# Distance broadcast in the first edge pass rebuilt: bf16 parts split at setup, a three-row matmul into PSUM, and the banks, tiles and semaphores around it

A Trainium2 kernel in raw Bass, reviewed for correctness before it was run.

## The reference

~~~python
import numpy as np
import jax
import jax.numpy as jnp
def _softmax(x, axis=-1):
    return jax.nn.softmax(x, axis=axis)
def _gelu(x):
    return jax.nn.gelu(x, approximate=True)
def _silu(x):
    return jax.nn.silu(x)
def _sigmoid(x):
    return jax.nn.sigmoid(x)
def _layernorm(x, axis=-1, eps=1e-05):
    m = jnp.mean(x, axis=axis, keepdims=True)
    v = jnp.var(x, axis=axis, keepdims=True)
    return (x - m) / jnp.sqrt(v + eps)
def _scatter_add(tgt, idx, src, axis=0):
    return tgt.at[idx].add(src)
def _segment_sum(src, seg, n):
    return jax.ops.segment_sum(src, seg, n)
kernel_name = 'mk_gnn_preln_d2_gnn_r8_683596'
def setup_inputs(seed: int=0):
    np.random.seed(seed)
    _w = jnp.asarray
    def _rec_inputs():
        import jax
        import jax.numpy as jnp
        _gk = jax.random.key(seed)
        x = -0.0003713 + 1 * jax.random.normal(jax.random.fold_in(_gk, 1), (12500, 128), jnp.float32)
        _s = jax.random.randint(jax.random.fold_in(_gk, 2), (100000,), 0, 12500, jnp.int32)
        _d = jax.random.randint(jax.random.fold_in(_gk, 3), (100000,), 0, 12500, jnp.int32)
        _loop = jnp.arange(12500, dtype=jnp.int32)
        src = jnp.concatenate([_s, _d, _loop])
        dst = jnp.concatenate([_d, _s, _loop])
        _o = jnp.argsort(dst, stable=True)
        src = src[_o]
        dst = dst[_o]
        edge_attr_128 = 9.41057e-06 + 1 * jax.random.normal(jax.random.fold_in(_gk, 12), (212500, 128), jnp.float32)
        edge_weight = jax.random.uniform(jax.random.fold_in(_gk, 14), (212500,), jnp.float32, 0.0, 0.999998)
        return (x, src, dst, edge_attr_128, edge_weight)
    x, src, dst, edge_attr_128, edge_weight = _rec_inputs()
    def _L0_gnn_setup():
        import jax, jax.numpy as jnp
        import numpy as np
        N = 12500
        E = 200000
        D = 128
        key = jax.random.key(seed)
        ks = jax.random.split(key, 8)
        x = jax.random.normal(ks[0], (N, D), dtype=jnp.float32)
        edge_index = jax.random.randint(ks[1], (2, E), 0, N, dtype=jnp.int32)
        edge_attr = jax.random.normal(ks[2], (E, D), dtype=jnp.float32)
        eps = jnp.zeros((), dtype=jnp.float32)
        s = 1.0 / np.sqrt(D)
        W1 = jax.random.uniform(ks[3], (D, D), jnp.float32, -s, s)
        b1 = jax.random.uniform(ks[4], (D,), jnp.float32, -s, s)
        W2 = jax.random.uniform(ks[5], (D, D), jnp.float32, -s, s)
        b2 = jax.random.uniform(ks[6], (D,), jnp.float32, -s, s)
        return {'x': x, 'edge_index': edge_index, 'edge_attr': edge_attr, 'eps': eps, 'W1': W1, 'b1': b1, 'W2': W2, 'b2': b2}
    _L0_gnn_all = _L0_gnn_setup()
    _L0_gnn_in = {k: v for k, v in _L0_gnn_all.items() if k in ('eps', 'W1', 'b1', 'W2', 'b2')}
    del _L0_gnn_all
    def _L1_gnn_setup():
        import jax, jax.numpy as jnp
        import numpy as np
        N_NODES = 3750
        DEGREE = 16
        N_EDGES = N_NODES * DEGREE
        F = 128
        F_OUT = 128
        ONSET = 0.8
        CUTOFF = 1.0
        def _ssp(x):
            return jax.nn.softplus(x) - jnp.log(2.0).astype(x.dtype)
        def _smooth_cutoff(d):
            t = (d - ONSET) / (CUTOFF - ONSET)
            ramp = 0.5 * (jnp.cos(jnp.float32(np.pi) * t) + 1.0)
            return jnp.where(d < ONSET, 1.0, jnp.where(d > CUTOFF, 0.0, ramp))
        key = jax.random.key(seed)
        ks = jax.random.split(key, 10)
        h = jax.random.normal(ks[0], (N_NODES, F), dtype=jnp.float32)
        edge_feat = jax.random.normal(ks[1], (N_EDGES, F), dtype=jnp.float32)
        dist = jax.random.uniform(ks[2], (N_EDGES,), dtype=jnp.float32)
        src = jax.random.randint(ks[3], (N_EDGES,), 0, N_NODES, dtype=jnp.int32)
        dst = jnp.repeat(jnp.arange(N_NODES, dtype=jnp.int32), DEGREE)
        s = 1.0 / np.sqrt(F)
        W1 = jax.random.normal(ks[4], (F, F), dtype=jnp.float32) * s
        b1 = jnp.zeros((F,), dtype=jnp.float32)
        W2 = jax.random.normal(ks[5], (F, F), dtype=jnp.float32) * s
        b2 = jnp.zeros((F,), dtype=jnp.float32)
        W3 = jax.random.normal(ks[6], (F, F_OUT), dtype=jnp.float32) * s
        b3 = jnp.zeros((F_OUT,), dtype=jnp.float32)
        return {'h': h, 'edge_feat': edge_feat, 'dist': dist, 'src': src, 'dst': dst, 'W1': W1, 'b1': b1, 'W2': W2, 'b2': b2, 'W3': W3, 'b3': b3}
    _L1_gnn_all = _L1_gnn_setup()
    _L1_gnn_in = {k: v for k, v in _L1_gnn_all.items() if k in ('W1', 'b1', 'W2', 'b2', 'W3', 'b3')}
    del _L1_gnn_all
    return {'x': x, 'src': src, 'dst': dst, 'edge_attr_128': edge_attr_128, 'edge_weight': edge_weight, 'L0_gnn_eps': _L0_gnn_in['eps'], 'L0_gnn_W1': _L0_gnn_in['W1'], 'L0_gnn_b1': _L0_gnn_in['b1'], 'L0_gnn_W2': _L0_gnn_in['W2'], 'L0_gnn_b2': _L0_gnn_in['b2'], 'L1_gnn_W1': _L1_gnn_in['W1'], 'L1_gnn_b1': _L1_gnn_in['b1'], 'L1_gnn_W2': _L1_gnn_in['W2'], 'L1_gnn_b2': _L1_gnn_in['b2'], 'L1_gnn_W3': _L1_gnn_in['W3'], 'L1_gnn_b3': _L1_gnn_in['b3']}
def reference(x, src, dst, edge_attr_128, edge_weight, L0_gnn_eps, L0_gnn_W1, L0_gnn_b1, L0_gnn_W2, L0_gnn_b2, L1_gnn_W1, L1_gnn_b1, L1_gnn_W2, L1_gnn_b2, L1_gnn_W3, L1_gnn_b3):
    import jax
    import jax.numpy as jnp
    def _L0_gnn_ref(x, edge_index, edge_attr, eps, W1, b1, W2, b2):
        import jax, jax.numpy as jnp
        import numpy as np
        N = 12500
        E = 200000
        D = 128
        src = edge_index[0]
        dst = edge_index[1]
        msg = jax.nn.relu(x[src] + edge_attr)
        aggr = jax.ops.segment_sum(msg, dst, num_segments=N)
        z = (1.0 + eps) * x + aggr
        h = jax.nn.relu(z @ W1 + b1)
        return h @ W2 + b2
    def _L1_gnn_ref(h, edge_feat, dist, src, dst, W1, b1, W2, b2, W3, b3):
        import jax, jax.numpy as jnp
        import numpy as np
        N_NODES = 3750
        DEGREE = 16
        N_EDGES = N_NODES * DEGREE
        F = 128
        F_OUT = 128
        ONSET = 0.8
        CUTOFF = 1.0
        def _ssp(x):
            return jax.nn.softplus(x) - jnp.log(2.0).astype(x.dtype)
        def _smooth_cutoff(d):
            t = (d - ONSET) / (CUTOFF - ONSET)
            ramp = 0.5 * (jnp.cos(jnp.float32(np.pi) * t) + 1.0)
            return jnp.where(d < ONSET, 1.0, jnp.where(d > CUTOFF, 0.0, ramp))
        N, Fdim = h.shape
        gamma = jnp.float32(Fdim)
        muk = jnp.linspace(0.0, 1.0, Fdim, dtype=jnp.float32)
        bf = jnp.exp(-gamma * (dist[:, None] - muk) ** 2)
        bf = _ssp(bf @ W1 + b1)
        bf = _ssp(bf @ W2 + b2)
        cut = _smooth_cutoff(dist)[:, None]
        msg = h[src] * edge_feat * bf * cut
        node_h = jax.ops.segment_prod(msg, dst, num_segments=N)
        return _ssp(node_h @ W3 + b3)
    edge_index = jnp.stack([src, dst])
    h = jnp.maximum(_layernorm(x, axis=-1), 0.0)
    x = x + _L0_gnn_ref(h, edge_index, edge_attr_128, L0_gnn_eps, L0_gnn_W1, L0_gnn_b1, L0_gnn_W2, L0_gnn_b2)
    h = jnp.maximum(_layernorm(x, axis=-1), 0.0)
    x = x + _L1_gnn_ref(h, edge_attr_128, edge_weight, src, dst, L1_gnn_W1, L1_gnn_b1, L1_gnn_W2, L1_gnn_b2, L1_gnn_W3, L1_gnn_b3)
    return x
_drawn_inputs = setup_inputs
def setup_inputs(seed=0):
    import zlib
    import numpy as np
    out = dict(_drawn_inputs(seed))
    spreads = {'L1_gnn_b1': (0.0, 0.8), 'L1_gnn_b2': (0.0, 0.8), 'L1_gnn_b3': (0.0, 0.523)}
    factors = {'edge_weight': 8.0,
     'L0_gnn_b1': 8.0,
     'L0_gnn_b2': 3.525,
     'L1_gnn_W1': 8.0,
     'L1_gnn_W2': 8.0,
     'L1_gnn_W3': 8.0}
    for name, (base, spread) in spreads.items():
        noise = np.random.default_rng([zlib.crc32(name.encode()), seed]).standard_normal(out[name].shape)
        drawn = base * np.exp(spread * noise) if base else spread * noise
        out[name] = jnp.asarray(drawn.astype(out[name].dtype))
    for name, factor in factors.items():
        out[name] = (out[name] * factor).astype(out[name].dtype)
    return out
~~~

## The kernel before

This version passed the check below.

Parts that the change does not touch are left out, as marked.

~~~python
from contextlib import ExitStack
import numpy as np
import concourse.bass as bass
from concourse import mybir
F32 = mybir.dt.float32
BF16 = mybir.dt.bfloat16
I32 = mybir.dt.int32
ALU = mybir.AluOpType
ACT = mybir.ActivationFunctionType
AX_X = mybir.AxisListType.X
P = 128
T = 4
B = P * T
UNROLL = 4
LN2 = float(np.log(2.0))
LN_EPS = 1e-5
EXP_CAP = 2.0 ** 60
Z_CAP = 40.0
GAMMA = 128.0
ONSET, CUTOFF = 0.8, 1.0
EXP_LN_TABLES = 6
def fills(b, slot, ring, per):
    return per // ring * (b - slot) + per
def wait(engine, semaphore, count):
    if not isinstance(count, int) or count > 0:
        engine.wait_ge(semaphore, count)
def landed(n, slot, ring, per=16):
    return per * len(range(slot, n, ring))
def pipeline(engine, n, tail, step):
    head, whole = 2 * UNROLL, n - n % UNROLL
    for s in range(min(head, whole)):
        step(s, s % UNROLL)
    if head < whole:
        with engine.Fori(head // UNROLL, whole // UNROLL) as turn:
            for u in range(UNROLL):
                step(turn * UNROLL + u, u)
    for s in range(whole, n + tail):
        step(s, s % UNROLL)
def program(nc, x_rows, x_cols, src_t, dst_t, prev_t, next_t, dst_rows, base, dist_t, dist_rows,
            edge, mu, ident_in, iota_in, eps, W01, b01, W02, b02, W11, b11, W12, b12, W13, b13, out):
    NG = x_rows.shape[0]
    NB = edge.shape[0]
    NN = NG * B
    AW = NN + P + 1
    NC = NB * T
    CH = NC // T
    assert NB % UNROLL == 0 and CH <= B
    h0_dram = nc.dram_tensor("h0", (NN, P), F32, kind="Internal").ap()
    h1_dram = nc.dram_tensor("h1", (NN, P), F32, kind="Internal").ap()
    x1_dram = nc.dram_tensor("x1_cols", (NG, P, B), F32, kind="Internal").ap()
    filt_dram = nc.dram_tensor("filtered_edges", (NB, P, B), F32, kind="Internal").ap()
    with ExitStack() as ctx:
        def sb(name, shape, dt=F32):
            return ctx.enter_context(nc.sbuf_tensor(name, shape, dt))
        def sem(name):
            return ctx.enter_context(nc.semaphore(name))
        def sems(name, n):
            return [sem(f"{name}{i}") for i in range(n)]
        bank = [ctx.enter_context(nc.psum_tensor(f"bank{i}", [P, B], F32)) for i in range(8)]
        ident = sb("ident", [P, P])
        iota = sb("iota", [P, B])
        ones = sb("ones", [P, P])
        ones_bf = sb("ones_bf", [P, P], BF16)
        neg_mu = sb("neg_mu", [P, 1])
        one_eps = sb("one_eps", [P, 1])
        half_pi = sb("half_pi", [P, 1])
        ln_eps = sb("ln_eps", [P, 1])
        w01, w02, w11, w12, w13 = (sb(n, [P, P]) for n in ("w01", "w02", "w11", "w12", "w13"))
        c01, c02, c11, c12, c13 = (sb(n, [P, 1]) for n in ("c01", "c02", "c11", "c12", "c13"))
        c11m, c12m, c13m = (sb(n, [P, 1]) for n in ("c11m", "c12m", "c13m"))
        place = sb("place", [P, NB, T])
        end_place = sb("end_place", [P, NB, T])
        cut_start = sb("cut_start", [P, NC])
        cut_rest = sb("cut_rest", [P, NC])
        code = sb("code", [1, NB], I32)
        acc = sb("acc", [P, AW])
        ga = [sb(f"gathered{i}", [P, B]) for i in range(4)]
        eb = [sb(f"edges{i}", [P, B]) for i in range(4)]
        mb = [sb(f"message{i}", [P, B]) for i in range(2)]
        hot = [sb(f"hot{i}", [P, B]) for i in range(2)]
        db = [sb(f"dist{i}", [P, B]) for i in range(2)]
        bf = [sb(f"basis{i}", [P, B]) for i in range(2)]
        pair = [sb(f"logs{i}", [P, 2 * B]) for i in range(2)]
        y1, y2 = [t[:, 0:B] for t in pair], [t[:, B:2 * B] for t in pair]
        a1 = [sb(f"hidden{i}", [P, B]) for i in range(2)]
        fo = [sb(f"filtered{i}", [P, B]) for i in range(2)]
        rest_rows, start_rows = mb, db
        rest, start = bf + y1, a1 + y2
        group = y1 + y2
        scan, scan_rows = fo, [sb(f"scan_rows{i}", [P, B]) for i in range(2)]
        win = [sb(f"window{i}", [P, P]) for i in range(2)]
        idx = [sb(f"idx{i}", [P, T], I32) for i in range(4)]
        stats = [sb(f"stats{i}", [P, T, 6]) for i in range(2)]
        mv = [sb(f"mean_var{i}", [P, T, 2]) for i in range(4)]
        rstd = [sb(f"rstd{i}", [P, T]) for i in range(4)]
        newton = [sb(f"newton{i}", [P, T]) for i in range(4)]
        shift = [sb(f"shift{i}", [P, T]) for i in range(4)]
        dst_i = sb("dst_i", [P, NC], I32)
        prev_i = sb("prev_i", [P, NC], I32)
# ... lines 100 to 102 left out
        bad_n = sb("bad_n", [1, NB])
        first_in = sem("first_in")
        const_in = sem("const_in")
        ends_set = sem("ends_set")
        setup_v = sem("setup_v")
        clamped = sem("clamped")
        cos_done = sem("cos_done")
        bad_ready = sem("bad_ready")
        bad_sum = sem("bad_sum")
        bad_read = sem("bad_read")
        bias_ready = sem("bias_ready")
        codes_ready = sem("codes_ready")
        cuts_ready = sem("cuts_ready")
        xa_in, xb_in, xc_in = sems("xa_in", 4), sems("xb_in", 4), sems("xc_in", 4)
        a_mv, a_rstd, a_shift, a_norm, a_turned, a_acc, a_log, a_newton = (sem("a_" + n) for n in (
            "mv", "rstd", "shift", "norm", "turned", "acc", "log", "newton"))
        b_hid, b_relu, b_mlp, b_x1, b_turned, b_mv, b_rstd, b_shift, b_norm, b_log, b_newton = (
            sem("b_" + n) for n in (
                "hid", "relu", "mlp", "x1", "turned", "mv", "rstd", "shift", "norm", "log", "newton"))
        c_z, c_cap, c_exp, c_log, c_ssp, c_sum = (sem("c_" + n) for n in (
            "z", "cap", "exp", "log", "ssp", "sum"))
        h0_out, h1_out = (sems(n, 2) for n in ("h0_out", "h1_out"))
        x1_out, out_out = (sems(n, 4) for n in ("x1_out", "out_out"))
        acc_ones = sem("acc_ones")
        gathers_due, edge_loops = sem("gathers_due"), sem("edge_loops")
        idx0_in, e_in = sems("idx0_in", 4), sems("e_in", 4)
        dist_in, g0_in, filt_out = sems("dist_in", 2), sems("g0_in", 4), sems("filt_out", 2)
        added, hot0, relu0, turned0, win0, acc0 = (sem(n) for n in (
            "added", "hot0", "relu0", "turned0", "win0", "acc0"))
        squared, basis = sem("squared"), sem("basis")
        z1_done, z2_done, exp_pair, cap_pair, log_pair, ssp1, ssp2 = (sem(n) for n in (
            "z1_done", "z2_done", "exp_pair", "cap_pair", "log_pair", "ssp1", "ssp2"))
        e_turned, filtered = sem("e_turned"), sem("filtered")
        idx1_in, f_in, g1_in = (sems(n, 4) for n in ("idx1_in", "f_in", "g1_in"))
        masked, h_turned, start_done, rest_done, scanned = (sem(n) for n in (
            "masked", "h_turned", "start_done", "rest_done", "scanned"))
        scan_turned, scan_copied, hot1, win1, no_end, acc1 = (sem(n) for n in (
            "scan_turned", "scan_copied", "hot1", "win1", "no_end", "acc1"))
        block = ctx.enter_context(nc.Block())
        first_consts = [(ident[:], ident_in), (one_eps[:], eps)]
        consts = [
            (dist_e[:], dist_t), (iota[:], iota_in), (neg_mu[:], mu),
            (w01[:], W01), (w02[:], W02), (w11[:], W11), (w12[:], W12), (w13[:], W13),
            (c01[:], b01), (c02[:], b02), (c11[:], b11), (c12[:], b12), (c13[:], b13),
# ... lines 147 to 149 left out
        FIRST, CONSTS = 16 * len(first_consts), 16 * len(consts)
# ... lines 151 to 161 left out
        def _(sp):
            def norm_x(s, u):
                if isinstance(s, int) and s == 1:
                    for tile, dram in first_consts:
                        sp.dma_start(tile, dram).then_inc(first_in, 16)
                if live(s, 0, NG):
                    wait(sp, a_norm, s - 3)
                    sp.dma_start(ga[u][:], x_rows[bass.ds(s, 1)].rearrange("a p c -> (a p) c")).then_inc(xa_in[u], 16)
                if live(s, 3, NG):
                    j, k = s - 3, (u - 3) % 2
                    wait(sp, a_norm, j + 1)
                    sp.dma_start(h0_dram[bass.ds(j * B, B), :].rearrange("(p t) f -> p (t f)", t=T),
                                 mb[k][:]).then_inc(h0_out[k], 16)
            pipeline(sp, NG, 3, norm_x)
            def edges_0(s, u):
                if live(s, 0, NB):
                    wait(sp, g0_in[u], fills(s, u, 4, 64) - 64)
                    sp.dma_start(idx[u][:], src_t[bass.ds(s, 1)].rearrange("a p t -> (a p) t")).then_inc(idx0_in[u], 16)
                if live(s, 1, NB):
                    b, k = s - 1, (u - 1) % 2
                    wait(sp, squared, b - 1)
                    sp.dma_start(db[k][:], dist_rows[bass.ds(b, 1), :].to_broadcast([P, B])).then_inc(dist_in[k], 16)
                if live(s, 2, NB):
                    b, r = s - 2, (u - 2) % 4
                    wait(sp, added, b - 3)
                    wait(sp, e_turned, b - 3)
                    sp.dma_start(eb[r][:], edge[bass.ds(b, 1)].rearrange("a p c -> (a p) c")).then_inc(e_in[r], 16)
                if live(s, 6, NB):
                    b, k = s - 6, u % 2
                    wait(sp, filtered, b + 1)
                    sp.dma_start(filt_dram[bass.ds(b, 1)].rearrange("a p c -> (a p) c"), fo[k][:]).then_inc(filt_out[k], 16)
            pipeline(sp, NB, 6, edges_0)
            def mlp_0(s, u):
                if live(s, 0, NG):
                    wait(sp, b_x1, s - 3)
                    sp.dma_start(eb[u][:], x_cols[bass.ds(s, 1)].rearrange("a p c -> (a p) c")).then_inc(xb_in[u], 16)
                if live(s, 4, NG):
                    j = s - 4
                    wait(sp, b_x1, j + 1)
                    sp.dma_start(x1_dram[bass.ds(j, 1)].rearrange("a p c -> (a p) c"), group[u][:]).then_inc(x1_out[u], 16)
                if live(s, 7, NG):
                    j, k = s - 7, (u - 7) % 2
                    wait(sp, b_norm, j + 1)
                    sp.dma_start(h1_dram[bass.ds(j * B, B), :].rearrange("(p t) f -> p (t f)", t=T),
                                 mb[k][:]).then_inc(h1_out[k], 16)
            sp.wait_ge(e_turned, NB)
            pipeline(sp, NG, 7, mlp_0)
            for k in range(2):
                sp.wait_ge(filt_out[k], 16 * NB // 2)
            def edges_1(s, u):
                if live(s, 0, NB):
                    r = u
                    wait(sp, g1_in[r], fills(s, r, 4, 64) - 64)
                    sp.dma_start(idx[r][:], src_t[bass.ds(s, 1)].rearrange("a p t -> (a p) t")).then_inc(idx1_in[r], 16)
                    wait(sp, rest_done, s - 3)
                    sp.dma_start(eb[r][:], filt_dram[bass.ds(s, 1)].rearrange("a p c -> (a p) c")).then_inc(f_in[r], 16)
            sp.wait_ge(b_x1, NG)
            pipeline(sp, NB, 0, edges_1)
            def last(s, u):
                if live(s, 0, NG):
                    wait(sp, c_sum, s - 3)
                    sp.dma_start(eb[u][:], x1_dram[bass.ds(s, 1)].rearrange("a p c -> (a p) c")).then_inc(xc_in[u], 16)
                if live(s, 2, NG):
                    j, r = s - 2, (u - 2) % 4
                    wait(sp, c_sum, j + 1)
                    sp.dma_start(out[bass.ds(j, 1)].rearrange("a p c -> (a p) c"), ga[r][:]).then_inc(out_out[r], 16)
            sp.wait_ge(rest_done, NB)
            for r in range(4):
# ... lines 230 to 234 left out
            for r in range(4):
                sp.wait_ge(out_out[r], landed(NG, r, 4))
        @block.gpsimd
        def _(pool):
            def gather_0(s, u):
                wait(pool, idx0_in[u], fills(s, u, 4, 16))
                wait(pool, added, s - 3)
                pool.sem_inc(gathers_due, 1)
                for t in range(T):
                    pool.indirect_dma_start(
                        out=ga[u][:, t * P:(t + 1) * P], out_offset=None, in_=h0_dram,
                        in_offset=bass.IndirectOffsetOnAxis(ap=idx[u][:, t:t + 1], axis=0)).then_inc(g0_in[u], 16)
            for tile, dram in consts:
                pool.dma_start(tile, dram).then_inc(const_in, 16)
            pool.wait_ge(a_norm, NG)
            for k in range(2):
                pool.wait_ge(h0_out[k], landed(NG, k, 2))
            pipeline(pool, NB, 0, gather_0)
            def gather_1(s, u):
                wait(pool, idx1_in[u], fills(s, u, 4, 16))
                wait(pool, masked, s - 3)
                pool.sem_inc(gathers_due, 1)
                for t in range(T):
                    pool.indirect_dma_start(
                        out=ga[u][:, t * P:(t + 1) * P], out_offset=None, in_=h1_dram,
                        in_offset=bass.IndirectOffsetOnAxis(ap=idx[u][:, t:t + 1], axis=0)).then_inc(g1_in[u], 16)
            pool.wait_ge(b_hid, NG)
            nc.gpsimd.memset(acc[:], 1.0).then_inc(acc_ones, 1)
            for k in range(2):
                pool.wait_ge(h1_out[k], landed(NG, k, 2))
            pipeline(pool, NB, 0, gather_1)
            def add_x1(s, u):
                wait(pool, c_ssp, s + 1)
                wait(pool, xc_in[u], fills(s, u, 4, 16))
                wait(pool, out_out[u], fills(s, u, 4, 16) - 16)
                nc.gpsimd.tensor_tensor(ga[u][:], group[u][:], eb[u][:], ALU.add).then_inc(c_sum, 1)
            pool.wait_ge(masked, NB)
            pipeline(pool, NG, 0, add_x1)
        @block.scalar
        def _(act):
# ... lines 275 to 280 left out
            def near_rstd(r, log_done, rstd_done, j):
                nc.scalar.activation(rstd[r][:], mv[r][:, :, 1], ACT.Ln, bias=ln_eps[:]).then_inc(log_done, 1)
                wait(act, log_done, j + 1)
                nc.scalar.activation(rstd[r][:], rstd[r][:], ACT.Exp, scale=-0.5).then_inc(rstd_done, 1)
# ... lines 285 to 289 left out
            def norm_a(s, u):
                if live(s, 2, NG):
                    j, k = s - 2, u % 2
                    wait(act, a_shift, j + 1)
                    wait(act, h0_out[k], fills(j, k, 2, 16) - 16)
                    wait(act, a_turned, j - 1)
                    norm(k, (u - 2) % 4, ga[(u - 2) % 4]).then_inc(a_norm, 1)
# ... lines 297 to 299 left out
            pipeline(act, NG, 2, norm_a)
            def edges_0(s, u):
                if live(s, 2, NB + 2):
                    wait(act, cap_pair, s - 1)
                    z = logs(s, 2, u % 2)
                    nc.scalar.activation(z, z, ACT.Ln, bias=0.5, scale=0.5).then_inc(log_pair, 1)
                if live(s, 2, NB):
                    b, k = s - 2, u % 2
                    wait(act, added, b + 1)
                    nc.scalar.activation(mb[k][:], mb[k][:], ACT.Relu).then_inc(relu0, 1)
                if live(s, 0, NB):
                    k = u % 2
                    wait(act, dist_in[k], fills(s, k, 2, 16))
                    wait(act, z1_done, s - 1)
                    nc.scalar.activation(bf[k][:], db[k][:], ACT.Square, bias=neg_mu[:]).then_inc(squared, 1)
                if live(s, 1, NB):
                    b, k = s - 1, (u - 1) % 2
                    wait(act, z1_done, b + 1)
                    wait(act, ssp1, b - 1)
                    done = nc.scalar.activation(y1[k][:], bank[k][:], ACT.Exp, bias=c11[:])
                    if not live(s, 3, NB):
                        done.then_inc(exp_pair, 1)
                if live(s, 3, NB):
                    b, k = s - 3, (u - 3) % 2
                    wait(act, z2_done, b + 1)
                    wait(act, ssp2, b - 1)
                    nc.scalar.activation(y2[k][:], bank[2 + k][:], ACT.Exp, bias=c12[:]).then_inc(exp_pair, 1)
                if live(s, 0, NB):
                    k = u % 2
                    wait(act, squared, s + 1)
                    nc.scalar.activation(bf[k][:], bf[k][:], ACT.Exp, scale=-GAMMA).then_inc(basis, 1)
            act.wait_ge(bias_ready, 1)
            act.wait_ge(a_turned, NG)
# ... lines 333 to 335 left out
            def mlp_0(s, u):
                if live(s, 0, NG):
                    wait(act, b_hid, s + 1)
                    wait(act, b_mlp, s - 1)
                    nc.scalar.activation(bf[u % 2][:], bank[u % 2][:], ACT.Relu, bias=c01[:]).then_inc(b_relu, 1)
                if live(s, 4, NG):
                    j, k = s - 4, u % 2
                    wait(act, b_shift, j + 1)
                    wait(act, h1_out[k], fills(j, k, 2, 16) - 16)
                    norm(k, u, bank[4 + u]).then_inc(b_norm, 1)
                if live(s, 2, NG):
# ... lines 347 to 351 left out
            act.wait_ge(clamped, 1)
            nc.scalar.activation(cut_rest[:], cut_rest[:], ACT.Sin, bias=half_pi[:], scale=-float(np.pi)).then_inc(cos_done, 1)
            exp_ln_tables()
            def edges_1(s, u):
                if live(s, 4, NB):
                    b, k = s - 4, u % 2
                    wait(act, win1, b + 1)
                    wait(act, acc1, b - 1)
                    nc.scalar.activation(win[k][:], bank[6 + k][:, P:2 * P], ACT.Copy, bias=1.0, scale=-1.0).then_inc(no_end, 1)
                if live(s, 3, NB):
                    b, k = s - 3, (u - 3) % 2
# ... lines 363 to 365 left out
                if live(s, 0, NB):
                    k = u % 2
                    wait(act, g1_in[u], fills(s, u, 4, 64))
                    wait(act, h_turned, s - 1)
                    for t in range(T):
# ... lines 371 to 373 left out
                        last = nc.scalar.activation(rest_rows[k][:, t * P:(t + 1) * P], ga[u][:, t * P:(t + 1) * P], ACT.Copy,
                                                    scale=cut_rest[:, bass.ds(s * T + t, 1)])
                    last.then_inc(masked, 1)
            act.wait_ge(b_norm, NG)
            for k in range(2):
                act.wait_ge(h1_out[k], landed(NG, k, 2))
            pipeline(act, NB, 4, edges_1)
            def last(s, u):
                wait(act, c_cap, s + 1)
                nc.scalar.activation(group[u][:], group[u][:], ACT.Exp).then_inc(c_exp, 1)
                wait(act, c_exp, s + 1)
                nc.scalar.activation(group[u][:], group[u][:], ACT.Ln, bias=0.5, scale=0.5).then_inc(c_log, 1)
            pipeline(act, NG, 0, last)
        @block.tensor
        def _(pe):
            def turn(out_bank, tile_of):
                for t in range(T):
                    last = nc.tensor.transpose(out_bank[:, t * P:(t + 1) * P], tile_of(t), ident[:])
                return last
            def turn_a(s, u):
                k = u % 2
                wait(pe, a_norm, s + 1)
                wait(pe, a_acc, s - 3)
                turn(bank[u], lambda t: mb[k][:, t * P:(t + 1) * P]).then_inc(a_turned, 1)
            pe.wait_ge(first_in, FIRST)
            pipeline(pe, NG, 0, turn_a)
            pe.wait_ge(bad_ready, 1)
            bad = cut_start
            for c in range(T):
                last = nc.tensor.matmul(bank[4 + c][0:1, 0:CH], ones[:, 0:1], bad[:, c * CH:(c + 1) * CH],
                                        start=True, stop=True)
            last.then_inc(bad_sum, 1)
            def edges_0(s, u):
                if live(s, 1, NB):
                    b, k = s - 1, (u - 1) % 2
                    wait(pe, basis, b + 1)
                    wait(pe, ssp1, b - 1)
                    nc.tensor.matmul(bank[k][:], w11[:], bf[k][:], start=True, stop=True).then_inc(z1_done, 1)
                if live(s, 3, NB):
                    b, k = s - 3, (u - 3) % 2
                    wait(pe, ssp1, b + 1)
                    wait(pe, ssp2, b - 1)
                    nc.tensor.matmul(bank[2 + k][:], w12[:], a1[k][:], start=True, stop=True).then_inc(z2_done, 1)
                if live(s, 4, NB):
                    b, r = s - 4, u % 4
                    wait(pe, e_in[r], fills(b, r, 4, 16))
                    wait(pe, filtered, b)
                    turn(bank[4], lambda t: eb[r][:, t * P:(t + 1) * P]).then_inc(e_turned, 1)
                if live(s, 2, NB):
                    b, k = s - 2, u % 2
                    wait(pe, relu0, b + 1)
                    wait(pe, acc0, b)
                    turn(bank[5], lambda t: mb[k][:, t * P:(t + 1) * P])
                    wait(pe, hot0, b + 1)
                    for t in range(T):
                        last = nc.tensor.matmul(bank[6 + k][:, 0:P], mb[k][:, t * P:(t + 1) * P],
                                                hot[k][:, t * P:(t + 1) * P], start=(t == 0), stop=(t == T - 1))
                    last.then_inc(win0, 1)
            pe.wait_ge(bad_read, 1)
            pe.wait_ge(a_acc, NG)
            pipeline(pe, NB, 4, edges_0)
            def mlp_0(s, u):
                if live(s, 0, NG):
                    k = u % 2
                    wait(pe, b_relu, s - 1)
                    nc.tensor.matmul(bank[k][:], w01[:], acc[:, bass.ds(s * B + 1, B)], start=True, stop=True).then_inc(b_hid, 1)
                if live(s, 1, NG):
                    j, k = s - 1, (u - 1) % 2
                    wait(pe, b_relu, j + 1)
                    wait(pe, b_x1, j - 1)
                    nc.tensor.matmul(bank[2 + k][:], w02[:], bf[k][:], start=True, stop=True).then_inc(b_mlp, 1)
                if live(s, 2, NG):
                    j, r = s - 2, (u - 2) % 4
# ... lines 447 to 452 left out
            def edges_1(s, u):
                if live(s, 1, NB):
# ... lines 455 to 457 left out
                    turn(bank[k], lambda t: start_rows[k][:, t * P:(t + 1) * P])
                    turn(bank[2 + k], lambda t: rest_rows[k][:, t * P:(t + 1) * P]).then_inc(h_turned, 1)
                if live(s, 2, NB):
                    b, k = s - 2, u % 2
# ... lines 462 to 464 left out
                if live(s, 3, NB):
# ... lines 466 to 473 left out
                    for t in range(T):
                        last = nc.tensor.matmul(bank[6 + k][:, P:2 * P], ones_bf[:], halves[:, t, :, 1],
                                                start=(t == 0), stop=(t == T - 1))
                    last.then_inc(win1, 1)
            pe.wait_ge(b_norm, NG)
            pipeline(pe, NB, 3, edges_1)
            def last_product(s, u):
                wait(pe, c_ssp, s - 3)
                nc.tensor.matmul(bank[u][:], w13[:], acc[:, bass.ds(s * B + 1, B)], start=True, stop=True).then_inc(c_z, 1)
            pe.wait_ge(acc1, NB)
            pipeline(pe, NG, 0, last_product)
        @block.vector
        def _(dve):
# ... lines 487 to 491 left out
            V = nc.vector
# ... lines 493 to 500 left out
            def moments(j, k, r, group, mv_done, old_j, old_r, newton_done, shift_done):
                q, y = newton[old_r][:], rstd[old_r][:]
                for t in range(T):
                    if live(j, 0, NG):
                        V.bn_stats(stats[k][:, t, :], group[:, t * P:(t + 1) * P])
                    if live(old_j, 0, NG):
                        if t == 0:
                            V.scalar_tensor_tensor(q, mv[old_r][:, :, 1], LN_EPS, y, ALU.add, ALU.mult).then_inc(newton_done, 1)
                        else:
                            wait(dve, newton_done, old_j * 4 + t)
                        if t == 1:
                            V.tensor_tensor(q, q, y, ALU.mult).then_inc(newton_done, 1)
                        if t == 2:
                            V.tensor_scalar(q, q, -0.5, 1.5, ALU.mult, ALU.add).then_inc(newton_done, 1)
                        if t == 3:
                            V.tensor_tensor(y, y, q, ALU.mult).then_inc(newton_done, 1)
                if live(j, 0, NG):
                    dve.drain()
                    for t in range(T):
                        last = V.bn_aggr(mv[r][:, t, :], stats[k][:, t, :])
                    last.then_inc(mv_done, 1)
                if live(old_j, 0, NG):
                    wait(dve, newton_done, old_j * 4 + 4)
                    V.scalar_tensor_tensor(shift[old_r][:], mv[old_r][:, :, 0], -1.0, y, ALU.mult, ALU.mult).then_inc(shift_done, 1)
            def norm_a(s, u):
# ... lines 526 to 530 left out
                if live(s, 0, NG):
                    wait(dve, xa_in[u], fills(s, u, 4, 16))
                    wait(dve, a_norm, s - 3)
                if live(s, 1, NG):
# ... lines 535 to 540 left out
            V.tensor_scalar(c12m[:], c12[:], -LN2, None, ALU.add)
            V.tensor_scalar(c13m[:], c13[:], -LN2, None, ALU.add).then_inc(bias_ready, 1)
            flat_place, bad, base_e = place[:].rearrange("p b t -> p (b t)"), cut_start[:], base_i[:].unsqueeze(2).to_broadcast([P, NB, T])
            V.tensor_tensor(bad, dst_i[:], prev_i[:], ALU.is_lt)
            link(V.tensor_tensor(place[:], dst_i[:].rearrange("p (b t) -> p b t", t=T), base_e, ALU.subtract))
            link(V.scalar_tensor_tensor(bad, flat_place, 0.0, bad, ALU.is_lt, ALU.add))
            V.scalar_tensor_tensor(bad, flat_place, float(P - 1), bad, ALU.is_gt, ALU.add).then_inc(bad_ready, 1)
            dve.wait_ge(bad_sum, 1)
            per = NB // T
# ... lines 550 to 553 left out
            dve.wait_ge(bad_read, 1)
            V.scalar_tensor_tensor(code[:], base_i[0:1, :], 1.0, bad_n[:], ALU.add, ALU.mult).then_inc(codes_ready, 1)
            def code_of(b):
                return dve.value_load(code[0:1, bass.ds(b, 1)], min_val=0, max_val=AW - P)
            def into_acc(first, ready, window, one_edge, done):
                with dve.If(first >= 1):
                    ready()
                    window(acc[:, bass.ds(first, P)]).then_inc(done, 1)
                with dve.Else():
                    ready()
# ... lines 564 to 572 left out
            def edges_0(s, u):
# ... lines 574 to 579 left out
                if live(s, 0, NB):
                    k = u % 2
                    wait(dve, g0_in[u], fills(s, u, 4, 64))
                    wait(dve, e_in[u], fills(s, u, 4, 16))
                    V.tensor_tensor(mb[k][:], ga[u][:], eb[u][:], ALU.add).then_inc(added, 1)
                    V.tensor_tensor(rows(hot[k]), rows(iota), place[:, bass.ds(s, 1), :].rearrange("p a t -> p (a t)").unsqueeze(2).to_broadcast([P, T, P]),
                                    ALU.is_equal).then_inc(hot0, 1)
                if live(s, 1, NB):
                    b, k = s - 1, (u - 1) % 2
                    def ready():
                        wait(dve, win0, b + 1)
                        wait(dve, acc0, b)
                    def window(columns):
                        return V.tensor_tensor(columns, columns, bank[6 + k][:, 0:P], ALU.add)
                    def one_edge(p, t):
                        column = node(b, p, t)
                        V.tensor_tensor(column, column, bank[5][:, bass.ds(p + t * P, 1)], ALU.add)
                    into_acc(first, ready, window, one_edge, acc0)
                if live(s, 0, NB + 2):
                    wait(dve, log_pair, s + 1)
                if live(s, 2, NB):
                    b, k = s - 2, u % 2
                    wait(dve, filt_out[k], fills(b, k, 2, 16) - 16)
                    V.scalar_tensor_tensor(fo[k][:], bank[2 + k][:], c12m[:], y2[k][:], ALU.add, ALU.max).then_inc(ssp2, 1)
                if live(s, 0, NB):
                    k = u % 2
                    V.scalar_tensor_tensor(a1[k][:], bank[k][:], c11m[:], y1[k][:], ALU.add, ALU.max).then_inc(ssp1, 1)
                if live(s, 2, NB):
                    b, k = s - 2, u % 2
# ... lines 609 to 616 left out
            def mlp_0(s, u):
                if live(s, 0, NG):
                    k = u % 2
                    wait(dve, b_mlp, s + 1)
                    wait(dve, xb_in[u], fills(s, u, 4, 16))
                    wait(dve, b_turned, s - 3)
                    wait(dve, x1_out[u], fills(s, u, 4, 16) - 16)
                    V.scalar_tensor_tensor(group[u][:], bank[2 + k][:], c02[:], eb[u][:], ALU.add, ALU.add).then_inc(b_x1, 1)
                if live(s, 1, NG):
                    wait(dve, b_turned, s)
                    wait(dve, b_norm, s - 4)
                if live(s, 2, NG):
                    wait(dve, b_rstd, s - 1)
                r = (u - 1) % 4
                moments(s - 1, r % 2, r, bank[4 + r], b_mv, s - 2, (u - 2) % 4, b_newton, b_shift)
            dve.wait_ge(squared, NB)
            pipeline(dve, NG, 2, mlp_0)
            link(V.tensor_scalar(cut_rest[:], dist_e[:], ONSET, CUTOFF, ALU.max, ALU.min))
            V.tensor_scalar(cut_rest[:], cut_rest[:], -ONSET, 1.0 / (CUTOFF - ONSET), ALU.add, ALU.mult).then_inc(clamped, 1)
            starts, ends, flat_end = prev_i[:].bitcast(F32), next_i[:].bitcast(F32), end_place[:].rearrange("p b t -> p (b t)")
            V.tensor_tensor(starts, dst_i[:], prev_i[:], ALU.not_equal)
            V.tensor_tensor(ends, dst_i[:], next_i[:], ALU.not_equal)
            dve.wait_ge(cos_done, 1)
            link(V.tensor_scalar(cut_rest[:], cut_rest[:], 1.0, 0.5, ALU.add, ALU.mult))
            link(V.scalar_tensor_tensor(cut_rest[:], dist_e[:], CUTOFF, cut_rest[:], ALU.is_le, ALU.mult))
            link(V.scalar_tensor_tensor(cut_rest[:], dist_e[:], ONSET, cut_rest[:], ALU.is_lt, ALU.max))
            link(V.tensor_tensor(cut_start[:], cut_rest[:], starts, ALU.mult))
            link(V.tensor_tensor(cut_rest[:], cut_rest[:], cut_start[:], ALU.subtract))
            V.scalar_tensor_tensor(flat_end, place[:].rearrange("p b t -> p (b t)"), 1.0, ends, ALU.add, ALU.mult).then_inc(cuts_ready, 1)
            dve.wait_ge(cuts_ready, 1)
            link(V.tensor_scalar(flat_end, flat_end, -1.0, None, ALU.add))
            def edges_1(s, u):
                if live(s, 4, NB):
# ... lines 650 to 655 left out
                if live(s, 4, NB):
                    b, k, r = s - 4, u % 2, u % 4
                    def ready():
                        wait(dve, no_end, b + 1)
                        wait(dve, acc1, b)
                    def window(columns):
                        V.tensor_tensor(win[k][:], win[k][:], bank[6 + k][:, 0:P], ALU.add)
                        dve.drain()
# ... lines 664 to 670 left out
                if live(s, 1, NB):
                    b, k, r = s - 1, (u - 1) % 2, (u - 1) % 4
                    wait(dve, h_turned, b + 1)
                    wait(dve, f_in[r], fills(b, r, 4, 16))
                    wait(dve, acc1, b - 3)
                    V.tensor_tensor(in_edge_order(start[r]), rows(bank[k]), rows(eb[r]), ALU.mult).then_inc(start_done, 1)
                    V.tensor_tensor(in_edge_order(rest[r]), rows(bank[2 + k]), rows(eb[r]), ALU.mult).then_inc(rest_done, 1)
                    wait(dve, rest_done, b + 1)
                    wait(dve, scan_turned, b - 1)
                    V.tensor_tensor_scan(scan[k][:], rest[r][:], start[r][:], 0.0, ALU.mult, ALU.add).then_inc(scanned, 1)
            dve.wait_ge(acc_ones, 1)
            for r in range(4):
                dve.wait_ge(x1_out[r], landed(NG, r, 4))
            pipeline(dve, NB, 4, edges_1)
            def last_group(s, u):
                if live(s, 0, NG):
                    wait(dve, c_z, s + 1)
                    wait(dve, c_sum, s - 3)
                    V.tensor_scalar(group[u][:], bank[u][:], c13[:], Z_CAP, ALU.add, ALU.min).then_inc(c_cap, 1)
                if live(s, 1, NG):
                    j, r = s - 1, (u - 1) % 4
                    wait(dve, c_log, j + 1)
                    V.scalar_tensor_tensor(group[r][:], bank[r][:], c13m[:], group[r][:], ALU.add, ALU.max).then_inc(c_ssp, 1)
            dve.wait_ge(masked, NB)
            pipeline(dve, NG, 1, last_group)
def kernel(x, src, dst, edge_attr_128, edge_weight, L0_gnn_eps, L0_gnn_W1, L0_gnn_b1, L0_gnn_W2,
# ... lines 697 to 720 left out
    arrays = {
# ... lines 722 to 732 left out
        "iota": np.broadcast_to(np.tile(np.arange(P, dtype=np.float32), T), (P, B)),
# ... lines 734 to 742 left out
    args = [nc.dram_tensor("in_" + name, a.shape, mybir.dt.from_np(a.dtype), kind="ExternalInput").ap()
            for name, a in arrays.items()]
    out = nc.dram_tensor("out_cols", (groups, P, B), F32, kind="ExternalOutput").ap()
# ... lines 746 to 750 left out
~~~

## The change

The first edge pass used to broadcast each batch of 512 distances to 128 partitions by DMA. This version splits every fp32 distance once, at setup on GpSimd, into three bf16 parts that sum to it exactly, and stores them in `dist_dram`. Each batch then loads only a `[3, 512]` tile, and a matmul against `ones_bf[0:PARTS, :]` sums and broadcasts the parts into `bank[7]`, where ScalarE squares them. The two scatter windows now share `bank[6]` to free that bank.

~~~diff
--- before.py
+++ after.py
@@ -17,8 +17,9 @@
 EXP_CAP = 2.0 ** 60
 Z_CAP = 40.0
 GAMMA = 128.0
 ONSET, CUTOFF = 0.8, 1.0
+PARTS = 3
 EXP_LN_TABLES = 6
 def fills(b, slot, ring, per):
     return per // ring * (b - slot) + per
 def wait(engine, semaphore, count):
@@ -43,12 +44,14 @@
     NN = NG * B
     AW = NN + P + 1
     NC = NB * T
     CH = NC // T
-    assert NB % UNROLL == 0 and CH <= B
+    NQ = NB // 4
+    assert NB % UNROLL == 0 and CH <= B and NQ <= P
     h0_dram = nc.dram_tensor("h0", (NN, P), F32, kind="Internal").ap()
     h1_dram = nc.dram_tensor("h1", (NN, P), F32, kind="Internal").ap()
     x1_dram = nc.dram_tensor("x1_cols", (NG, P, B), F32, kind="Internal").ap()
+    dist_dram = nc.dram_tensor("dist_parts", (NB, PARTS, B), BF16, kind="Internal").ap()
     filt_dram = nc.dram_tensor("filtered_edges", (NB, P, B), F32, kind="Internal").ap()
     with ExitStack() as ctx:
         def sb(name, shape, dt=F32):
             return ctx.enter_context(nc.sbuf_tensor(name, shape, dt))
@@ -77,15 +80,15 @@
         ga = [sb(f"gathered{i}", [P, B]) for i in range(4)]
         eb = [sb(f"edges{i}", [P, B]) for i in range(4)]
         mb = [sb(f"message{i}", [P, B]) for i in range(2)]
         hot = [sb(f"hot{i}", [P, B]) for i in range(2)]
-        db = [sb(f"dist{i}", [P, B]) for i in range(2)]
+        parts = [sb(f"dist_parts{i}", [PARTS, B], BF16) for i in range(4)]
         bf = [sb(f"basis{i}", [P, B]) for i in range(2)]
         pair = [sb(f"logs{i}", [P, 2 * B]) for i in range(2)]
         y1, y2 = [t[:, 0:B] for t in pair], [t[:, B:2 * B] for t in pair]
         a1 = [sb(f"hidden{i}", [P, B]) for i in range(2)]
         fo = [sb(f"filtered{i}", [P, B]) for i in range(2)]
-        rest_rows, start_rows = mb, db
+        rest_rows, start_rows = mb, [sb(f"start_rows{i}", [P, B]) for i in range(2)]
         rest, start = bf + y1, a1 + y2
         group = y1 + y2
         scan, scan_rows = fo, [sb(f"scan_rows{i}", [P, B]) for i in range(2)]
         win = [sb(f"window{i}", [P, P]) for i in range(2)]
@@ -125,12 +128,13 @@
         x1_out, out_out = (sems(n, 4) for n in ("x1_out", "out_out"))
         acc_ones = sem("acc_ones")
         gathers_due, edge_loops = sem("gathers_due"), sem("edge_loops")
         idx0_in, e_in = sems("idx0_in", 4), sems("e_in", 4)
-        dist_in, g0_in, filt_out = sems("dist_in", 2), sems("g0_in", 4), sems("filt_out", 2)
+        quarter_in, split, parts_out = sem("quarter_in"), sem("split"), sem("parts_out")
+        dist_in, g0_in, filt_out = sems("dist_in", 4), sems("g0_in", 4), sems("filt_out", 2)
         added, hot0, relu0, turned0, win0, acc0 = (sem(n) for n in (
             "added", "hot0", "relu0", "turned0", "win0", "acc0"))
-        squared, basis = sem("squared"), sem("basis")
+        spread, squared, basis = sem("spread"), sem("squared"), sem("basis")
         z1_done, z2_done, exp_pair, cap_pair, log_pair, ssp1, ssp2 = (sem(n) for n in (
             "z1_done", "z2_done", "exp_pair", "cap_pair", "log_pair", "ssp1", "ssp2"))
         e_turned, filtered = sem("e_turned"), sem("filtered")
         idx1_in, f_in, g1_in = (sems(n, 4) for n in ("idx1_in", "f_in", "g1_in"))
@@ -177,11 +181,11 @@
                 if live(s, 0, NB):
                     wait(sp, g0_in[u], fills(s, u, 4, 64) - 64)
                     sp.dma_start(idx[u][:], src_t[bass.ds(s, 1)].rearrange("a p t -> (a p) t")).then_inc(idx0_in[u], 16)
                 if live(s, 1, NB):
-                    b, k = s - 1, (u - 1) % 2
-                    wait(sp, squared, b - 1)
-                    sp.dma_start(db[k][:], dist_rows[bass.ds(b, 1), :].to_broadcast([P, B])).then_inc(dist_in[k], 16)
+                    b, r = s - 1, (u - 1) % 4
+                    wait(sp, spread, b - 3)
+                    sp.dma_start(parts[r][:], dist_dram[bass.ds(b, 1)].rearrange("a k c -> (a k) c")).then_inc(dist_in[r], 16)
                 if live(s, 2, NB):
                     b, r = s - 2, (u - 2) % 4
                     wait(sp, added, b - 3)
                     wait(sp, e_turned, b - 3)
@@ -189,8 +193,9 @@
                 if live(s, 6, NB):
                     b, k = s - 6, u % 2
                     wait(sp, filtered, b + 1)
                     sp.dma_start(filt_dram[bass.ds(b, 1)].rearrange("a p c -> (a p) c"), fo[k][:]).then_inc(filt_out[k], 16)
+            sp.wait_ge(parts_out, 16 * 4)
             pipeline(sp, NB, 6, edges_0)
             def mlp_0(s, u):
                 if live(s, 0, NG):
                     wait(sp, b_x1, s - 3)
@@ -245,8 +250,25 @@
                         out=ga[u][:, t * P:(t + 1) * P], out_offset=None, in_=h0_dram,
                         in_offset=bass.IndirectOffsetOnAxis(ap=idx[u][:, t:t + 1], axis=0)).then_inc(g0_in[u], 16)
             for tile, dram in consts:
                 pool.dma_start(tile, dram).then_inc(const_in, 16)
+            for q in range(4):
+                pool.dma_start(eb[q][0:NQ, :], dist_rows[q * NQ:(q + 1) * NQ, :]).then_inc(quarter_in, 16)
+            pool.wait_ge(quarter_in, 16 * 4)
+            for q in range(4):
+                high = pair[q % 2][0:NQ, :].bitcast(BF16)
+                left, k = eb[q][0:NQ, :], q % 2
+                if q >= 2:
+                    pool.wait_ge(parts_out, 16 * (q - 1))
+                for i in range(PARTS):
+                    part = high[:, i * B:(i + 1) * B]
+                    nc.gpsimd.tensor_copy(part, left).then_inc(split, 1)
+                    pool.wait_ge(split, q * (2 * PARTS - 1) + 2 * i + 1)
+                    if i < PARTS - 1:
+                        nc.gpsimd.tensor_tensor(left, left, part, ALU.subtract).then_inc(split, 1)
+                        pool.wait_ge(split, q * (2 * PARTS - 1) + 2 * i + 2)
+                pool.dma_start(dist_dram[q * NQ:(q + 1) * NQ].rearrange("b k c -> b (k c)"),
+                               high[:, 0:PARTS * B]).then_inc(parts_out, 16)
             pool.wait_ge(a_norm, NG)
             for k in range(2):
                 pool.wait_ge(h0_out[k], landed(NG, k, 2))
             pipeline(pool, NB, 0, gather_0)
@@ -308,11 +330,11 @@
                     wait(act, added, b + 1)
                     nc.scalar.activation(mb[k][:], mb[k][:], ACT.Relu).then_inc(relu0, 1)
                 if live(s, 0, NB):
                     k = u % 2
-                    wait(act, dist_in[k], fills(s, k, 2, 16))
+                    wait(act, spread, s + 1)
                     wait(act, z1_done, s - 1)
-                    nc.scalar.activation(bf[k][:], db[k][:], ACT.Square, bias=neg_mu[:]).then_inc(squared, 1)
+                    nc.scalar.activation(bf[k][:], bank[7][:], ACT.Square, bias=neg_mu[:]).then_inc(squared, 1)
                 if live(s, 1, NB):
                     b, k = s - 1, (u - 1) % 2
                     wait(act, z1_done, b + 1)
                     wait(act, ssp1, b - 1)
@@ -403,8 +425,12 @@
                 last = nc.tensor.matmul(bank[4 + c][0:1, 0:CH], ones[:, 0:1], bad[:, c * CH:(c + 1) * CH],
                                         start=True, stop=True)
             last.then_inc(bad_sum, 1)
             def edges_0(s, u):
+                if live(s, 0, NB):
+                    wait(pe, dist_in[u], fills(s, u, 4, 16))
+                    wait(pe, squared, s)
+                    nc.tensor.matmul(bank[7][:], ones_bf[0:PARTS, :], parts[u][:], start=True, stop=True).then_inc(spread, 1)
                 if live(s, 1, NB):
                     b, k = s - 1, (u - 1) % 2
                     wait(pe, basis, b + 1)
                     wait(pe, ssp1, b - 1)
@@ -425,9 +451,9 @@
                     wait(pe, acc0, b)
                     turn(bank[5], lambda t: mb[k][:, t * P:(t + 1) * P])
                     wait(pe, hot0, b + 1)
                     for t in range(T):
-                        last = nc.tensor.matmul(bank[6 + k][:, 0:P], mb[k][:, t * P:(t + 1) * P],
+                        last = nc.tensor.matmul(bank[6][:, k * P:(k + 1) * P], mb[k][:, t * P:(t + 1) * P],
                                                 hot[k][:, t * P:(t + 1) * P], start=(t == 0), stop=(t == T - 1))
                     last.then_inc(win0, 1)
             pe.wait_ge(bad_read, 1)
             pe.wait_ge(a_acc, NG)
@@ -589,9 +615,9 @@
                     def ready():
                         wait(dve, win0, b + 1)
                         wait(dve, acc0, b)
                     def window(columns):
-                        return V.tensor_tensor(columns, columns, bank[6 + k][:, 0:P], ALU.add)
+                        return V.tensor_tensor(columns, columns, bank[6][:, k * P:(k + 1) * P], ALU.add)
                     def one_edge(p, t):
                         column = node(b, p, t)
                         V.tensor_tensor(column, column, bank[5][:, bass.ds(p + t * P, 1)], ALU.add)
                     into_acc(first, ready, window, one_edge, acc0)
@@ -628,9 +654,8 @@
                 if live(s, 2, NG):
                     wait(dve, b_rstd, s - 1)
                 r = (u - 1) % 4
                 moments(s - 1, r % 2, r, bank[4 + r], b_mv, s - 2, (u - 2) % 4, b_newton, b_shift)
-            dve.wait_ge(squared, NB)
             pipeline(dve, NG, 2, mlp_0)
             link(V.tensor_scalar(cut_rest[:], dist_e[:], ONSET, CUTOFF, ALU.max, ALU.min))
             V.tensor_scalar(cut_rest[:], cut_rest[:], -ONSET, 1.0 / (CUTOFF - ONSET), ALU.add, ALU.mult).then_inc(clamped, 1)
             starts, ends, flat_end = prev_i[:].bitcast(F32), next_i[:].bitcast(F32), end_place[:].rearrange("p b t -> p (b t)")
~~~

## The check

The check is the build for the chip, then a run in the instruction-level simulator with its race detector on. The run must end, and the outputs must be finite and agree with the reference within bounds. The ways it can end:

A. it passes
B. a data race: two accesses to the same memory (SBUF, PSUM or DRAM) that nothing orders, a PSUM bank conflict among them
C. a semaphore race: a wait that different increments can meet, or an increment or clear that is not ordered with a wait and can change what the wait sees
D. deadlock or hang: instructions wait on each other for ever, whether the build finds the cycle, the simulator stops, or the run times out
E. NaN or inf turns up in an output or on the way
F. wrong values: finite, but they differ from the reference by more than the check allows
G. a read of memory that was never written or still holds another tile's data, or an access out of bounds
H. the build refuses the kernel: no space, an operand or instruction that the hardware rules do not allow, or a check of the builder such as low-precision accumulation
I. the chip stops the program with an error

## The review, before the run

Sizes: 212500 edges in batches of 512 give about NB = 416, so NQ = 104 (at most 128) and CH = 416.

**Setup split on GpSimd: least trusted.** Four quarters pass through two staging tiles, `pair[q % 2]`, and every store counts on one semaphore: `.then_inc(parts_out, 16)`. Before staging is reused the code runs `pool.wait_ge(parts_out, 16 * (q - 1))`.
- At q = 2 the wait is for 16. The stores of quarters 0 and 1 have both been issued, and nothing between them waits for the first to land. The semaphore can reach 32, so 16 may come from store 0, store 1 or a mixture.
- The wait is meant to show that store 0 has finished reading `pair[0]`. It does not, and the next `tensor_copy` overwrites `pair[0]`.
- At q = 3 the wait is for 32, with three stores possibly outstanding. It is meant to show store 1 done, but stores 0 and 2 could supply the count.
- Sharing the Pool queue does not order completions. The Trainium skill's DMA page ("DMA: Bandwidth & Descriptors") warns that early completions of a later DMA can fill an earlier DMA's count, and asks for one semaphore per in-flight slot.
- Other DMA rings in the file use one semaphore per slot (`h0_out`, `filt_out`, `dist_in`) or wait for the full total (`quarter_in`, the four gathers on `g0_in[u]`). This is the only visible partial wait with several DMAs outstanding.
- The simulated values would probably be right. A detector looking at ordering should still object.

**Rest of the split.** `split` rises by 5 per quarter. The waits `q * 5 + 2 * i + 1` and `+ 2` match, and the last one precedes the store. `quarter_in` is awaited at its total of 64. `sp.wait_ge(parts_out, 16 * 4)` is also the total, so the `dist_dram` reads and the later `eb` loads are ordered. ScalarE's first write to `pair` in the edge pass follows through `dist_in`, `spread`, `basis` and `z1_done`.

**Shapes.** `pair` viewed as bf16 is 2048 wide and 1536 columns are written and stored. The store is `[104, 1536]` on both sides, and the load is `[3, 512]` on both sides.

**`parts` ring.** The load of batch b waits for `spread` at b-3, so matmul b-4 is done before its slot is refilled. Each `dist_in[r]` has one load outstanding, and `fills(s, u, 4, 16)` gives 16 per reuse.

**`bank[7]`.** PE waits for `squared >= s` before writing batch s, and ScalarE waits for `spread >= s + 1` before reading. Its earlier use for the bad-row sums is closed by `pe.wait_ge(bad_read, 1)`. Its later use in the node MLP follows the last `basis` wait on PE.

**`bank[6]`.** Both windows share it, but PE waits for `acc0 >= b` before batch b's matmuls. VectorE has therefore finished with window b-1. There is no bank collision, and no `start=True` lands inside another open group.

**Deadlock.** PE step s needs Square s-1. That needs ScalarE and VectorE work resting only on PE steps up to s-1, and loads that SP can issue by then. GpSimd's split waits for nothing from the edge pass. No cycle was found.

**Removed `dve.wait_ge(squared, NB)`.** The last Square still reaches VectorE through `basis`, `z1_done`, `exp_pair` and `log_pair`. `start_rows` now has its own tiles.

**Numerics.** Three bf16 parts cover 24 significand bits and each subtraction is exact. Products with 1.0 summed in fp32 restore the distance.

**Space and initialisation.** The four `parts` tiles add about 4 KiB per partition to roughly 170 KiB. About six semaphores are added to roughly 120. The setting of `ones_bf` is not shown. It is probably a VectorE memset before `bad_ready`, which PE awaits.

**Build.** A GpSimd cast copy, a mixed-dtype subtract and a K = 3 bf16 matmul into fp32 all look legal.

Chances: A 20%, B 8%, C 60%, D 3%, E 1%, F 2%, G 2%, H 4%, I 0%.

Forecast: C.

## The result

The version failed with a semaphore race.

~~~text
SemaphoreRace: Pool (I-760) waits for semaphore $174 parts_out >= 16, which can be met by Pool (I-747) (incremented it to 16) and also by Pool (I-758) (incremented it to 32): on hardware the wait may pass after either.
~~~

## The repair

A later version passed the same check. Against the failing version:

~~~diff
--- before.py
+++ after.py
@@ -123,19 +123,19 @@
             sem("b_" + n) for n in (
                 "hid", "relu", "mlp", "x1", "turned", "mv", "rstd", "shift", "norm", "log", "newton"))
         c_z, c_cap, c_exp, c_log, c_ssp, c_sum = (sem("c_" + n) for n in (
             "z", "cap", "exp", "log", "ssp", "sum"))
         h0_out, h1_out = (sems(n, 2) for n in ("h0_out", "h1_out"))
         x1_out, out_out = (sems(n, 4) for n in ("x1_out", "out_out"))
         acc_ones = sem("acc_ones")
         gathers_due, edge_loops = sem("gathers_due"), sem("edge_loops")
         idx0_in, e_in = sems("idx0_in", 4), sems("e_in", 4)
-        quarter_in, split, parts_out = sem("quarter_in"), sem("split"), sem("parts_out")
+        quarter_in, split, parts_out = sem("quarter_in"), sem("split"), sems("parts_out", 2)
         dist_in, g0_in, filt_out = sems("dist_in", 4), sems("g0_in", 4), sems("filt_out", 2)
         added, hot0, relu0, turned0, win0, acc0 = (sem(n) for n in (
             "added", "hot0", "relu0", "turned0", "win0", "acc0"))
         spread, squared, basis = sem("spread"), sem("squared"), sem("basis")
         z1_done, z2_done, exp_pair, cap_pair, log_pair, ssp1, ssp2 = (sem(n) for n in (
             "z1_done", "z2_done", "exp_pair", "cap_pair", "log_pair", "ssp1", "ssp2"))
         e_turned, filtered = sem("e_turned"), sem("filtered")
         idx1_in, f_in, g1_in = (sems(n, 4) for n in ("idx1_in", "f_in", "g1_in"))
         masked, h_turned, start_done, rest_done, scanned = (sem(n) for n in (
@@ -188,19 +188,20 @@
                 if live(s, 2, NB):
                     b, r = s - 2, (u - 2) % 4
                     wait(sp, added, b - 3)
                     wait(sp, e_turned, b - 3)
                     sp.dma_start(eb[r][:], edge[bass.ds(b, 1)].rearrange("a p c -> (a p) c")).then_inc(e_in[r], 16)
                 if live(s, 6, NB):
                     b, k = s - 6, u % 2
                     wait(sp, filtered, b + 1)
                     sp.dma_start(filt_dram[bass.ds(b, 1)].rearrange("a p c -> (a p) c"), fo[k][:]).then_inc(filt_out[k], 16)
-            sp.wait_ge(parts_out, 16 * 4)
+            for k in range(2):
+                sp.wait_ge(parts_out[k], 16 * 2)
             pipeline(sp, NB, 6, edges_0)
             def mlp_0(s, u):
                 if live(s, 0, NG):
                     wait(sp, b_x1, s - 3)
                     sp.dma_start(eb[u][:], x_cols[bass.ds(s, 1)].rearrange("a p c -> (a p) c")).then_inc(xb_in[u], 16)
                 if live(s, 4, NG):
                     j = s - 4
                     wait(sp, b_x1, j + 1)
                     sp.dma_start(x1_dram[bass.ds(j, 1)].rearrange("a p c -> (a p) c"), group[u][:]).then_inc(x1_out[u], 16)
@@ -249,31 +250,31 @@
                     pool.indirect_dma_start(
                         out=ga[u][:, t * P:(t + 1) * P], out_offset=None, in_=h0_dram,
                         in_offset=bass.IndirectOffsetOnAxis(ap=idx[u][:, t:t + 1], axis=0)).then_inc(g0_in[u], 16)
             for tile, dram in consts:
                 pool.dma_start(tile, dram).then_inc(const_in, 16)
             for q in range(4):
                 pool.dma_start(eb[q][0:NQ, :], dist_rows[q * NQ:(q + 1) * NQ, :]).then_inc(quarter_in, 16)
             pool.wait_ge(quarter_in, 16 * 4)
             for q in range(4):
-                high = pair[q % 2][0:NQ, :].bitcast(BF16)
-                left, k = eb[q][0:NQ, :], q % 2
+                k = q % 2
+                left, halves = eb[q][0:NQ, :], pair[k][0:NQ, :].bitcast(BF16)
                 if q >= 2:
-                    pool.wait_ge(parts_out, 16 * (q - 1))
+                    pool.wait_ge(parts_out[k], 16)
                 for i in range(PARTS):
-                    part = high[:, i * B:(i + 1) * B]
+                    part = halves[:, i * B:(i + 1) * B]
                     nc.gpsimd.tensor_copy(part, left).then_inc(split, 1)
                     pool.wait_ge(split, q * (2 * PARTS - 1) + 2 * i + 1)
                     if i < PARTS - 1:
                         nc.gpsimd.tensor_tensor(left, left, part, ALU.subtract).then_inc(split, 1)
                         pool.wait_ge(split, q * (2 * PARTS - 1) + 2 * i + 2)
                 pool.dma_start(dist_dram[q * NQ:(q + 1) * NQ].rearrange("b k c -> b (k c)"),
-                               high[:, 0:PARTS * B]).then_inc(parts_out, 16)
+                               halves[:, 0:PARTS * B]).then_inc(parts_out[k], 16)
             pool.wait_ge(a_norm, NG)
             for k in range(2):
                 pool.wait_ge(h0_out[k], landed(NG, k, 2))
             pipeline(pool, NB, 0, gather_0)
             def gather_1(s, u):
                 wait(pool, idx1_in[u], fills(s, u, 4, 16))
                 wait(pool, masked, s - 3)
                 pool.sem_inc(gathers_due, 1)
                 for t in range(T):
~~~

## Why

**The fault.** In the setup split on GpSimd, four quarters of the distances pass through two staging tiles:

`high = pair[q % 2][0:NQ, :].bitcast(BF16)`

Each quarter ends in a store from its staging tile to `dist_dram`. All four stores count on the same semaphore: `.then_inc(parts_out, 16)`. The only guard on reuse of a staging tile is

`if q >= 2:`
`pool.wait_ge(parts_out, 16 * (q - 1))`

**The order of events.**
1. Quarter 0 fills `pair[0]` and issues store 0. Nothing waits for it.
2. Quarter 1 fills `pair[1]`. Its waits are all on `split`, which counts GpSimd copies and subtractions. Then it issues store 1, again with no wait.
3. Quarter 2 waits for `parts_out >= 16`, because 16 * (2 - 1) = 16. By then both stores have been issued, and together they are worth 32.

The wait is meant to show that store 0 has finished with `pair[0]`. The count cannot tell whose increments arrived.

**The message.** The tool names a Pool wait for `parts_out >= 16`. Only the q = 2 wait has that value on Pool. The two increments it names, "incremented it to 16" and "incremented it to 32", are the first and second stores. The spacing agrees: quarter 1 has three copies, two subtractions and five waits, so its store comes 11 instructions after store 0, and I-758 is 11 after I-747. The wait is I-760 rather than I-759. The number between them is not accounted for, but the semaphore name and value identify the wait without it.

The q = 3 wait has the same form: it asks for 32, and store 2 can also be outstanding. The tool message does not mention it.

**The repair.** Three changes work together:
- `parts_out` becomes `sems("parts_out", 2)`, one semaphore per staging tile.
- Each store increments `parts_out[k]` with `k = q % 2`.
- The reuse guard becomes `pool.wait_ge(parts_out[k], 16)`.

At q = 2 only store 0 has been issued on `parts_out[0]`. At q = 3 only store 1 has been issued on `parts_out[1]`. Store 2 cannot be issued until store 0's full 16 has arrived, and likewise for store 3 and store 1. Each value 16 therefore has one possible source.

The SP wait must follow the split: `sp.wait_ge(parts_out[k], 16 * 2)` for both k. It waits for the whole total of each semaphore, as the old `16 * 4` did for the shared one, so that old wait was not ambiguous.

This cures the fault. The guard now proves that the store which read this staging tile is complete. The two stores may still overlap each other, as before.

Renaming `high` to `halves` has no effect. Nor does setting `k` on an earlier line, since the failing version already set it before the guard. The matmul broadcast, the moves to `bank[6]` and `bank[7]`, the `parts` ring and the removed `squared` wait are the same in both versions, and the later version passed.

**Not settled.** No output values of the failing run are shown. Whether the q = 3 wait alone would have been reported was not run.

## On a chip

It could do harm on a chip. By the Trainium skill's "DMA: Bandwidth & Descriptors", up to 16 engines finish independently and each adds 1, so fast engines that have finished both stores can make up the 16 while a slow engine is still on store 0; the q = 2 copy would then overwrite `pair[0]` under that read and put wrong distances into `dist_dram`. How likely this is with quarter 1's five GpSimd operations between the stores is not shown.

## The review in hindsight

The review was right, and the step that decided it was listing what could be outstanding at the partial wait: "The stores of quarters 0 and 1 have both been issued, and nothing between them waits for the first to land. The semaphore can reach 32". That is the tool's message almost number for number. It also separated this wait from the total waits on `quarter_in` and from the final `16 * 4` on SP, so it did not blame the wrong line.

One point was too loose. It says the 16 "may come from store 0, store 1 or a mixture", as if these were equal dangers on hardware. The skill's DMA page says an engine's increment lands only after that engine's earlier writes. The dangerous case is therefore the mixture, where some engines have counted twice and another not at all. The forecast does not depend on this.

Its remark that "the simulated values would probably be right" is not tested by the run, which shows only the race.

## What to carry to other kernels

When DMAs from a ring of staging buffers share one completion semaphore, add up at each wait every increment issued on that semaphore since it was zero. If the sum is more than the value the wait asks for, and a later DMA was issued before the counted ones were awaited, the wait alone does not say which buffer is free. Use one semaphore per buffer, and check that no second DMA is issued on it before the first is awaited, or wait for the full total issued; issuing the DMAs in order from one queue does not repair it. Look for this whenever a double buffer is added to setup code as a short unrolled loop.
